# A change to a kernel

A Trainium2 kernel in Tile. Each change is traced through the code before it is run; then its result is given, and at the end why.

## The inputs

From the reference program:

~~~python
kernel_name = 'mk_recurrent_d1_jaxref_r2_9a3359'
_drawn_inputs = setup_inputs
def setup_inputs(seed: int=0):
    np.random.seed(seed)
    _w = jnp.asarray
    def _L0_attn_setup():
        import jax, jax.numpy as jnp
        import numpy as np
        D_MODEL = 512
        N_HEADS = 16
        D_K = D_MODEL // N_HEADS
        WINDOW = 256
        NEG_INF = -1e+30
        key = jax.random.key(seed)
        ks = jax.random.split(key, 9)
        d = D_MODEL
        scale = 0.02
        return {'x': jax.random.normal(ks[0], (1, 1024, d), dtype=jnp.float32), 'Wq': jax.random.normal(ks[1], (d, d), dtype=jnp.float32) * scale, 'bq': jax.random.normal(ks[2], (d,), dtype=jnp.float32) * scale, 'Wk': jax.random.normal(ks[3], (d, d), dtype=jnp.float32) * scale, 'bk': jax.random.normal(ks[4], (d,), dtype=jnp.float32) * scale, 'Wv': jax.random.normal(ks[5], (d, d), dtype=jnp.float32) * scale, 'bv': jax.random.normal(ks[6], (d,), dtype=jnp.float32) * scale, 'Wo': jax.random.normal(ks[7], (d, d), dtype=jnp.float32) * scale, 'bo': jax.random.normal(ks[8], (d,), dtype=jnp.float32) * scale}
    _L0_attn_in = _L0_attn_setup()
    def _L0_ffn_setup():
        import jax, jax.numpy as jnp
        import numpy as np
        MAX_VAL = 100.0
        key = jax.random.key(seed)
        k1, k2, k3 = jax.random.split(key, 3)
        B, S, D_IN, D_OUT = (4, 4096, 512, 512)
        x = jax.random.normal(k1, (B, S, D_IN), dtype=jnp.float32)
        weights = jax.random.normal(k2, (D_OUT, D_IN), dtype=jnp.float32)
        scale = jnp.ones((D_OUT,), dtype=jnp.float32)
        bias = jax.random.normal(k3, (D_OUT,), dtype=jnp.float32)
        return {'x': x, 'weights': weights, 'scale': scale, 'bias': bias}
    _L0_ffn_in = _L0_ffn_setup()
    _d = {'L0_attn_x': _L0_attn_in['x'], 'L0_attn_Wq': _L0_attn_in['Wq'], 'L0_attn_bq': _L0_attn_in['bq'], 'L0_attn_Wk': _L0_attn_in['Wk'], 'L0_attn_bk': _L0_attn_in['bk'], 'L0_attn_Wv': _L0_attn_in['Wv'], 'L0_attn_bv': _L0_attn_in['bv'], 'L0_attn_Wo': _L0_attn_in['Wo'], 'L0_attn_bo': _L0_attn_in['bo'], 'L0_ffn_weights': _L0_ffn_in['weights'], 'L0_ffn_scale': _L0_ffn_in['scale'], 'L0_ffn_bias': _L0_ffn_in['bias']}
    _x0 = _d['L0_attn_x']
    _d['L0_attn_x'] = jax.random.normal(jax.random.fold_in(jax.random.key(seed), 1), (8, 1024, 512), dtype=_x0.dtype)
    del _x0
    return _d
def setup_inputs(seed=0):
    import zlib
    import numpy as np
    out = dict(_drawn_inputs(seed))
    spreads = {'L0_ffn_scale': (1.0, 0.2)}
    factors = {'L0_attn_bq': 22.212, 'L0_attn_bk': 64.0, 'L0_ffn_bias': 3.253}
    for name, (base, spread) in spreads.items():
        noise = np.random.default_rng([zlib.crc32(name.encode()), seed]).standard_normal(out[name].shape)
        drawn = base * np.exp(spread * noise) if base else spread * noise
        out[name] = jnp.asarray(drawn.astype(out[name].dtype))
    for name, factor in factors.items():
        out[name] = (out[name] * factor).astype(out[name].dtype)
    return out
~~~

## The kernel

This version passes the check below. Parts that the changes do not touch are left out, as marked.

~~~python
import math
from contextlib import ExitStack
import concourse.bass as bass
import concourse.tile as tile
from concourse import mybir
from concourse.masks import make_identity
from concourse._compat import with_exitstack
F32 = mybir.dt.float32
F32R = mybir.dt.float32r
BF16 = mybir.dt.bfloat16
AF = mybir.ActivationFunctionType
ALU = mybir.AluOpType
AX = mybir.AxisListType
P = 128
B = 8
L = 1024
D = 512
H = 16
DK = D // H
WINDOW = 256
NT = L // P
NC = D // P
NH = P // DK
HALF = 512
# ... lines 25 to 57 left out
LAST = {1: 6, 0: 8}
TOTAL = {1: 0, 0: 7}
@with_exitstack
def tile_gated_window_attention(
    ctx: ExitStack,
    tc: tile.TileContext,
    x: bass.AP,
    wq: bass.AP,
    bq: bass.AP,
    wk: bass.AP,
    bk: bass.AP,
    wv: bass.AP,
    bv: bass.AP,
    wo: bass.AP,
    bo: bass.AP,
    fw: bass.AP,
    fscale: bass.AP,
    fbias: bass.AP,
    out: bass.AP,
):
    nc = tc.nc
    PSUM = bass.MemoryType.PSUM
    def pool(name, bufs, **kw):
        return ctx.enter_context(tc.tile_pool(name=name, bufs=bufs, **kw))
    const = pool("const", 1)
    xpool = pool("xpool", 5)
    xres = pool("xres", 3)
# ... lines 85 to 98 stand in the diff
    ctx.enter_context(tc.manual_schedule())
    def head_rows(h):
        return slice(h * DK, (h + 1) * DK)
    def bank(name, dtype=F32, n=512):
        return ps_t.tile([P, n], dtype, tag="bank", name=name)
    def temp(name):
        return tmp.tile([P, D], F32, tag="tmp", name=name)
    def tokens(a, b, it):
        return a[b].rearrange("(w m) d -> m w d", w=NW)[it * MT : (it + 1) * MT]
    xt = {}
    def load_x(b, it):
        where, tag = (vpool, "v") if (b, it // 4) == (0, 1) else (xpool, "x")
        t = where.tile([P, D], F32, tag=tag, name=f"x_{b}_{it}")
        nc.sync.dma_start(t, tokens(x, b, it))
        xt[b, it] = t
    staged = {}
    def fetch_weight(name, src, tiles, queue):
        staged[name] = [t[:, o, :] for t in tiles for o in range(t.shape[1])]
        n = D // len(tiles)
        for i, t in enumerate(tiles):
            queue.dma_start(t, src[i * n : (i + 1) * n, :].rearrange("(o p) d -> p o d", p=P))
    def chunks(where, tag, name):
        t = where.tile([P, NC, D], F32, tag=tag, name=name)
        return [t[:, 0:2, :], t[:, 2:4, :]]
    for it in range(4):
# ... lines 124 to 130 left out
    for it in range(4, NT):
# ... lines 132 to 135 left out
    rows = {}
# ... lines 137 to 139 left out
        rows[name] = t
    fetch_weight(
        "wo", wo,
        [heads.tile([P, 1, D], F32, tag="a0", name=f"wo_st_{o}") for o in range(NC)], nc.sync,
    )
    ident = const.tile([P, P], F32, name="ident")
# ... lines 146 to 153 left out
    after = const.tile([P, P], BF16, name="after")
# ... lines 155 to 173 left out
    class Work:
        def __init__(
            self, cost, run, split=None, edge=False, late=False, ready=None, turn=False,
            opens=False, closes=False, slow=False,
        ):
            self.cost, self.run, self.split = cost, run, split
            self.edge, self.late, self.turn = edge or turn, late, turn
            self.opens, self.closes, self.slow = opens, closes, closes and slow
            self.ready = ready or (lambda: True)
            self.early = False
    wT = {}
    copies = [0]
    def evacuate(dst, src):
        copies[0] += 1
        if copies[0] % 2:
            nc.vector.tensor_copy(dst, src)
        else:
            nc.scalar.copy(dst, src)
    def turn_weight(name):
        def turn(c):
            if c == 0:
                wT[name] = const.tile(
                    [P, NC, D], F32R if name == "fw" else F32, name=f"{name}T"
                )
            dst = wT[name]
            if name == "wk" and c % 2:
                ps = ps_a.tile([P, 512], F32, tag="av", name=f"wkT_{c}")
            else:
                ps = bank(f"{name}T_{c}")
            for o in range(NC):
                nc.tensor.transpose(
                    ps[:, o * P : (o + 1) * P], staged[name][o][:, c * P : (c + 1) * P], ident
                )
            if name == "fw":
# ... lines 208 to 220 stand in the diff
        mv, rstd, shift_by = {}, {}, {}
        def stats(i, it):
            if i == 0:
                mv[0] = small.tile([P, 4, 2], F32, tag="mv", name=f"mv_{b}_{half}")
            st = small.tile([P, 6], F32, tag="st", name=f"st_{b}_{it}")
            nc.vector.bn_stats(st, xt[b, it])
            nc.vector.bn_aggr(mv[0][:, i, :], st)
        def scale(lo=0, hi=4):
            if lo == 0:
                rstd[0] = small.tile([P, 4], F32, tag="rstd", name=f"rstd_{b}_{half}")
            r = rstd[0][:, lo:hi]
            nc.gpsimd.tensor_scalar(r, mv[0][:, lo:hi, 1], EPS, None, ALU.add)
# ... lines 233 to 235 left out
            shift_by[0] = small.tile([P, 4], F32, tag="nmr", name=f"nmr_{b}_{half}")
            scaled.add((b, half))
            nc.gpsimd.tensor_tensor(shift_by[0], mv[0][:, :, 0], rstd[0], ALU.mult)
            nc.gpsimd.tensor_scalar(shift_by[0], shift_by[0], -1.0, None, ALU.mult)
        def normalise(i, it):
            x = xt[b, it]
            normed.add((b, it))
            if b == 0:
                nc.vector.tensor_scalar(
                    x, x, mv[0][:, i, 0:1], rstd[0][:, i : i + 1], ALU.subtract, ALU.mult
# ... lines 246 to 250 left out
        def turn(i, it):
            if (b, half) not in xnT:
                xnT[b, half] = seq.tile([P, NC, HALF], F32, tag="xnT", name=f"xnT_{b}_{half}")
            turned.add((b, it))
            ps = bank(f"xnT_ps_{b}_{it}")
            x = xt.pop((b, it))
            normed.discard((b, it))
            for c in range(NC):
                nc.tensor.transpose(ps[:, c * P : (c + 1) * P], x[:, c * P : (c + 1) * P], ident)
            nc.scalar.copy(
                xnT[b, half][:, :, i * P : (i + 1) * P], ps.rearrange("p (c t) -> p c t", c=NC)
            )
# ... lines 263 to 268 left out
    def xn_cols(b, it):
        return xnT[b, it // 4][:, :, (it % 4) * P : (it % 4 + 1) * P]
    vt, qt, kt, gd = {}, {}, {}, {}
    def product(name, pairs, cost, after, ready=None, slow=False):
        hold = []
        n = len(pairs)
        def chunk(i, lo=0, hi=512):
            if i == 0 and lo == 0:
                hold.append(bank(name))
            lhsT, rhs = pairs[i]()
            for q in range(NH):
                cols = head_rows(q)
                nc.tensor.matmul(
                    hold[0][cols, lo:hi], lhsT=lhsT[:, cols], rhs=rhs[:, lo:hi],
                    start=(i == 0 and lo == 0), stop=(i == n - 1), skip_group_check=True,
                )
            if i == n - 1 and hi == 512:
                after(hold[0])
        def work(i):
            def piece(lo, hi, split=None):
                return Work(
                    (hi - lo) / 512 * cost, lambda: chunk(i, lo, hi), split, ready=ready,
                    opens=i == 0 and lo == 0, closes=i == n - 1 and hi == 512, slow=slow,
                )
            def split(part):
                at = min(max(64 * math.ceil(part / cost * 8 - 0.3), 192), 320)
# ... lines 295 to 311 stand in the diff
            if (b, g) not in into:
                into[b, g] = qk.tile([P, L], F32, tag=which, name=f"{which}_{b}_{g}")
            nc.scalar.activation(
                into[b, g][:, half * HALF : (half + 1) * HALF], ps, AF.Identity,
                bias=bias[:, g : g + 1], scale=1.0,
            )
        return product(
            f"{which}_ps_{b}_{g}_{half}",
            [
                (lambda c=c: (wT[w][:, c, g * P : (g + 1) * P], xnT[b, half][:, c, :]))
                for c in range(NC)
            ],
            0.86,
# ... lines 325 to 336 stand in the diff
            y[0] = temp(f"y_{b}_{it}")
            nc.vector.tensor_tensor(ps, ps, rows["fscale"], ALU.mult)
            nc.vector.tensor_tensor(y[0], ps, rows["fbias"], ALU.add)
            nc.gpsimd.tensor_scalar(y[0], y[0], MAX_VAL, -MAX_VAL, ALU.min, ALU.max)
        def squash():
            t[0] = temp(f"t_{b}_{it}")
            nc.scalar.activation(t[0], y[0], AF.Tanh, scale=0.5)
        def finish():
            nc.vector.scalar_tensor_tensor(t[0], t[0], 1.0, y[0], ALU.add, ALU.mult)
            if b not in gd:
                gd[b] = spill.tile([NT, P, D], F32, tag="g", name=f"g_{b}")
            nc.sync.dma_start(gd[b][it], t[0])
        squash = Work(0, squash, ready=lambda: 0 in y)
        finish = Work(0, finish, ready=lambda: 0 in t)
        hold = []
        def passes(i):
            if i == 0:
                hold.append(bank(f"y_ps_{b}_{it}"))
            for c in range(NC):
                nc.tensor.matmul(
                    hold[0], lhsT=part[i][:, c, :], rhs=wT["fw"][:, c, :],
# ... lines 358 to 363 stand in the diff
            passes(1)
        if plain:
            main = product(
                f"y_ps_{b}_{it}",
                [(lambda c=c: (xn_cols(b, it)[:, c, :], wT["fw"].bitcast(F32)[:, c, :]))
                 for c in range(NC)],
                0.86,
                after,
                slow=True,
            )
            return None, main, squash, finish
        halves = [
            Work(1.0, lambda: passes(0), edge=True, ready=lambda: bool(part), opens=True),
            Work(1.0, lambda: passes(1), ready=lambda: bool(hold), closes=True, slow=True),
        ]
        main = Work(
# ... lines 380 to 386 stand in the diff
    pm = const.tile([P, 2, NT, NH], F32, name="pm")
    nc.gpsimd.memset(pm, LOWEST)
    shift = {}
    def quad(name):
        return ps_q.tile([P, NH, 512], F32, tag="quad", name=name)
    def maxima_quad(b, g, n):
        sc = quad(f"s_{b}_{g}_{n}")
        at, fresh = 0, False
        for i, lo, hi in S_QUADS[n]:
            w = hi - lo
            if lo <= i * P < hi:
                for h in range(NH):
                    nc.tensor.matmul(
                        sc[:, h, at + w - P : at + w],
                        lhsT=place_of[head_rows(h), :],
                        rhs=after[head_rows(h), :],
                        start=not fresh,
                        stop=False,
                        skip_group_check=True,
                    )
                fresh = True
            at += w
        at = 0
        for i, lo, hi in S_QUADS[n]:
            w = hi - lo
            for h in range(NH):
                nc.tensor.matmul(
# ... lines 414 to 418 left out
                    skip_group_check=True,
# ... lines 420 to 422 left out
        at = 0
# ... lines 424 to 429 left out
    def shift_parts(half):
        its = slice(half * 4, half * 4 + 4)
        m = small.tile([P, 4, NH, 4], F32, tag="m", name="m", bufs=2)
        part = mt.rearrange("p i (h r) -> p i h r", h=NH)[:, its]
        both = pm.rearrange("p c i h -> p i h c")[:, its]
        def reduce(out, of, op=ALU.add, **kw):
# ... lines 436 to 445 left out
        ps = bank(f"mT_ps_{b}_{g}_{half}", BF16)
# ... lines 447 to 452 left out
        at, segs = 0, []
# ... lines 454 to 461 left out
        for k, (f, j, lo, w, at) in enumerate(segs):
# ... lines 463 to 472 left out
        for f, j, lo, w, at in segs:
# ... lines 474 to 483 left out
        for f, j, lo, w, at in segs:
# ... lines 485 to 502 left out
    aT = {}
    def attend_quad(b, g, n):
        segs, _ = segments(n)
        for k, (f, j, lo, w, at) in enumerate(segs):
# ... lines 507 to 509 left out
            for h in range(NH):
                nc.tensor.matmul(
# ... lines 512 to 516 left out
                    skip_group_check=True,
                )
    def add_probs(b, g, n):
        def add(f, m, lo, w, at):
            t, p = pts[b, g, TOTAL[f]], pts[b, g, m]
            n_at_once = max(HALF // w, 1)
            for h in range(0, NH, n_at_once):
                hs = slice(h, h + n_at_once)
                nc.gpsimd.tensor_tensor(
                    t[:, hs, lo : lo + w], t[:, hs, lo : lo + w], p[:, hs, at : at + w], ALU.add
                )
        for f, j, lo, w, at in segments(n)[0]:
# ... lines 529 to 536 left out
    def keep_sum(b, g, f, ps):
        aT[b, g, f] = heads.tile([P, HALF], F32, tag=f"a{f}", name=f"aT_{b}_{g}_{f}")
        nc.scalar.copy(aT[b, g, f], ps)
    def sum_keys(b, g, f):
        ps = bank(f"sum_{b}_{g}_{f}")
        for h in range(NH):
            nc.tensor.matmul(
# ... lines 544 to 548 left out
                skip_group_check=True,
            )
        keep_sum(b, g, f, ps)
    sums = {}
    def sum_quad(b, g, n):
        segs, _ = segments(n)
        for k, (f, j, lo, w, at) in enumerate(segs):
            first = n == FIRST[f]
            last = n == LAST[f] and all(s[0] != f for s in segs[k + 1 :])
            if first:
                sums[f] = bank(f"sum_{b}_{g}_{f}")
            for h in range(NH):
                nc.tensor.matmul(
                    sums[f][head_rows(h), lo : lo + w],
                    lhsT=ones,
                    rhs=pts[b, g, n][:, h, at : at + w],
                    start=first,
                    stop=last,
                    skip_group_check=True,
                )
            if last:
                keep_sum(b, g, f, sums[f])
# ... lines 571 to 582 stand in the diff
            nc.sync.dma_start(g, gd[b][it])
            xr = xres.tile([P, D], F32, tag="io", name=f"xb_{b}_{it}")
            nc.sync.dma_start(xr, tokens(x, b, it))
            back[it] = g, xr
        def after(ps):
            gb, xr = back.pop(it)
            s = temp(f"s_{b}_{it}")
            nc.vector.tensor_tensor(ps, ps, rows["bo"], ALU.add)
# ... lines 591 to 601 stand in the diff
        def ahead():
            nc.gpsimd.tensor_tensor(s, gb, rows["bo"], ALU.mult)
            nc.gpsimd.tensor_tensor(xr, xr, s, ALU.add)
        def rest():
            for part, queue in enumerate((nc.sync, nc.scalar)):
                at = slice(part * 256, part * 256 + 256)
                ps = bank(f"o_ps_{b}_{it}_{part}")
                for g in range(NC):
                    for h in range(NH):
                        cols = slice((it % 4) * P + h * DK, (it % 4) * P + (h + 1) * DK)
# ... lines 612 to 618 stand in the diff
                        )
                nc.vector.tensor_tensor(s[:, at], ps[:, 0:256], gb[:, at], ALU.mult)
                nc.vector.tensor_tensor(s[:, at], s[:, at], xr[:, at], ALU.add)
                queue.dma_start(tokens(out, b, it)[:, :, at], s[:, at])
        return ahead, rest
    def row_work():
        wide = []
        def spread():
            wide.append(temp("bvb").rearrange("p (c t) -> p c t", c=NC))
# ... lines 628 to 653 stand in the diff
        def __init__(self, at, main):
            self.at, self.main, self.head, self.tail = at, main, [], []
            self.early = False
        def work(self):
            def free(fns):
                return [fn if isinstance(fn, Work) else Work(0, fn) for fn in fns]
            works = free(self.head) + self.main + free(self.tail)
            for w in works:
# ... lines 662 to 667 stand in the diff
        for word in text.split():
            kind, number = word[0], word.strip("'")[1:]
            bb = b + word.count("'")
            i = len(blocks)
            if kind == "|":
                for block in blocks:
                    block.early = block.early or block.at == (b, g)
                continue
            if kind == "N":
                half = int(number)
                stats, scale, normalise, turn = norm_work(b + 1, half)
                for k in range(4):
                    done = lambda key=(b + 1, 4 * half + k): key in normed
                    there = lambda key=(b + 1, 4 * half + k): key in xt
                    link(
                        i - 5 + (2 + k // 2 if half else 0) + k // 2,
                        Work(0, stats[k], late=True, ready=there),
                    )
                    by = lambda key=(b + 1, half): key in scaled
                    link(i + half + max(1, k), Work(0, normalise[k], ready=by))
                    link(i + half + 2 + k, Work(0.5, turn[k], turn=True, ready=done))
                link(i - 2 + 2 * half, Work(0, scale, late=True, ready=there))
                continue
            if kind == "-":
# ... lines 692 to 707 stand in the diff
                    link(i - 3, split)
                later = 1 if b in (0, B - 1) else 0
                link(i + 2 + later, squash)
                link(i + 3 + later, finish)
            blocks.append(Block((b, g), main))
    for b in range(B):
        for g in range(NC):
            n0 = len(blocks)
            plan(b, g, (OPENING if b == 0 else STEADY if b + 1 < B else CLOSING)[g])
            if b + 1 == B:
                continue
            if g == 0:
                for it in range(4):
                    link(n0 + 1 + it, lambda b=b, it=it: load_x(b + 1, it))
            elif g == 1:
                for k in range(4):
                    ready = lambda key=(b + 1, k - 1): key[1] < 0 or key in turned
                    fn = lambda b=b, it=4 + k: load_x(b + 1, it)
                    link(n0 + 5 + k, Work(0, fn, ready=ready), True)
    for i, fn, tail in links:
        block = blocks[min(max(i, 0), len(blocks) - 1)]
        if isinstance(fn, Work) and fn.cost:
            block.main.insert(len(block.main) - 1, fn)
        elif tail or i >= len(blocks):
            block.tail.append(fn)
        else:
            block.head.append(fn)
    def beside(b, g):
        return [work for block in blocks if block.at == (b, g) for work in block.work()]
    class Beside:
        def __init__(self, work, own):
            self.work = list(work)
            self.own = list(own)
# ... lines 741 to 749 left out
        def fill(self, want, kept=None, early=False, turns=1):
            spent, edge, put_off = 0.0, [], []
            since, slow, next_open = 9.0, False, False
            while self.work:
# ... lines 754 to 789 left out
                if w.closes:
                    since, slow, next_open = 0.0, w.slow, False
# ... lines 792 to 815 left out
    for _ in range(24):
        nc.tensor.transpose(warm[:, 0:P], ident, ident)
    for fn in turn_weight("wk"):
        fn()
    ps = bank("bias_ps")
    nc.tensor.transpose(ps[:, 0 : 3 * NC], bias_r, ident[0 : 3 * NC, 0 : 3 * NC])
    nc.scalar.copy(bias_c, ps[:, 0 : 3 * NC])
    stats, scale, normalise, turn = norms[0]
# ... lines 824 to 829 left out
    for k in range(4):
        turn[k]()
    for w in heads_work(0, 0, 0, "k"):
        w.run()
# ... lines 834 to 838 left out
        scale(k, k + 2)
    for fn in turn_weight("wq"):
        fn()
    for w in heads_work(0, 0, 0, "q"):
        w.run()
    for k in range(4):
        norms[1][2][k]()
        norms[1][3][k]()
    for w in heads_work(0, 0, 1, "q"):
        w.run()
# ... lines 849 to 862 stand in the diff
        if n == 6:
            shift_parts(1)
        if n == NQ - 1:
            shift_parts(0)
        start.fill(start.share())
        if n == 7:
            shift_rows(0, 0, 1)
    start.fill(1e9)
    steps = [(b, g, n) for b in range(B) for g in range(NC) for n in range(NQ)]
    for s, (b, g, n) in enumerate(steps):
        last = (b, g) == (B - 1, NC - 1)
        nxt = None if last else (b, g + 1) if g + 1 < NC else (b + 1, 0)
        old = None if (b, g) == (0, 0) else (b, g - 1) if g else (b - 1, NC - 1)
        turn = {0: (b, g, 0), 7: (*nxt, 1) if nxt else None}.get(n)
        add = {LAST[1] + 2: None if last else (b, g, 1), 2: (*old, 0) if old else None}.get(n)
        now, kept = side(b, g), []
        mine = now.own[0]
        share = now.share()
        line = [now, side(*nxt)] if nxt else [now]
        def fill(want, kept=None, turns=1):
            spent = 0.0
            for one in line:
                if spent < want - 0.1:
                    spent += one.fill(want - spent, kept, one is not now, turns)
# ... lines 887 to 890 left out
        if s:
            attend_quad(*steps[s - 1])
            if last and n:
                sum_quad(*steps[s - 1])
            else:
                add_probs(*steps[s - 1])
        if add:
            sum_keys(*add)
            invert(*add, 0)
        if n == 0 and old is not None:
            invert(*old, 1, 2)
            invert(*old, 1, 3)
        first = nxt is not None and turn and now.closes_slowly(1.2 - mine)
# ... lines 904 to 912 stand in the diff
        if nxt is not None:
            maxima_quad(*nxt, n)
            if n == 6:
                shift_parts(1)
            if n == 8:
                shift_parts(0)
        if add:
            invert(*add, 1)
        if old is not None:
            if n == 0:
# ... lines 923 to 928 left out
        if last and n == LAST[1] + 1:
            for part in range(4):
                invert(b, g, 1, part)
            normalise_heads(b, g, 1)
        for w in kept:
            w.run()
# ... lines 935 to 940 left out
        if n == NQ - 1:
# ... lines 942 to 945 left out
            continue
        for w in behind[:2]:
            w.run()
        del behind[:2]
    b, g = B - 1, NC - 1
    attend_quad(b, g, NQ - 1)
    sum_quad(b, g, NQ - 1)
    units = {it: output_work(b, it) for it in range(NT)}
    order = (4, 5, 6, 7, 0, 1, 2, 3)
    units[4][0]()
    for i, it in enumerate(order):
        if i + 1 < NT:
            units[order[i + 1]][0]()
        if it < 4:
            invert(b, g, 0, it)
            normalise_heads(b, g, 0, it)
        if it == order[-1]:
            rest()
            continue
# ... lines 965 to 972 stand in the diff
    "L0_attn_bq",
    "L0_attn_Wk",
    "L0_attn_bk",
    "L0_attn_Wv",
    "L0_attn_bv",
    "L0_attn_Wo",
    "L0_attn_bo",
    "L0_ffn_weights",
    "L0_ffn_scale",
    "L0_ffn_bias",
]
_OUTS = [((B, L, D), "float32")]
def kernel(**inputs):
# ... lines 986 to 992 left out
    for name in _INS:
        a = _np.ascontiguousarray(inputs[name])
        arrays[f"in_{name}_dram"] = a
        args.append(
            nc.dram_tensor(
# ... lines 998 to 1000 left out
    for i, (shape, dtype) in enumerate(_OUTS):
        dt = _mybir.dt.from_np(_np.dtype(dtype))
        args.append(nc.dram_tensor(f"out_{i}_dram", shape, dt, kind="ExternalOutput").ap())
# ... lines 1004 to 1008 left out
~~~

## The check

Each version is built for the chip and then run in the instruction-level simulator with its race detector on. The run must end, and the outputs must be finite and agree with the reference within bounds. A version can fail by a data race, a semaphore race, a deadlock, NaN or inf, wrong values, a read of memory that it has not written, or a refusal by the build. The simulator fills memory that was never written with NaN and refuses most reads of bytes that still belong to an earlier tile. Tile gives a tile its slot at its first write; tiles of one tag take their slots in the order in which the code first writes them, while other ready work may be reordered; a deadlock over slots is found when the kernel is built.

## Change 1, to the kernel above

~~~diff
--- before.py
+++ after.py
@@ -85,14 +85,18 @@
     seq = pool("seq", 2)
     vpool = pool("vpool", 12)
     qk = pool("qk", 3)
-    heads = pool("heads", 6)
+    heads = pool("heads", 5)
     probs = pool("probs", 2)
     total = pool("total", 1)
     tmp = pool("tmp", 5)
     parts = pool("parts", 1)
+    raw = pool("raw", 3)
+    sums_p = pool("sums", 1)
+    wvo = pool("wvo", 1)
     rows_p = pool("rows", 1)
     small = pool("small", 4)
     spill = pool("spill", 2, space=bass.MemoryType.DRAM)
+    kept_w = pool("kept_w", 1, space=bass.MemoryType.DRAM)
     ps_q = pool("ps_q", 1, space=PSUM)
     ps_a = pool("ps_a", 2, space=PSUM)
     ps_t = pool("ps_t", 2, space=PSUM)
@@ -208,13 +212,61 @@
                 sg = temp(f"sign_{c}")
                 nc.vector.tensor_scalar(sg, ps, 0.0, 2.0, ALU.is_ge, ALU.mult)
                 nc.vector.tensor_scalar(dst[:, c, :], sg, -1.0, None, ALU.add)
-            elif name == "wo":
-                nc.scalar.mul(dst[:, c, :], ps, 0.5)
             elif name == "wk":
                 nc.scalar.copy(dst[:, c, :], ps)
             else:
                 evacuate(dst[:, c, :], ps)
         return [lambda c=c: turn(c) for c in range(NC)]
+    BLOCKS = ("A11", "A12", "A22", "S1", "S2", "S3", "S4")
+    wb, block_d = {}, {}
+    def wb_tile(name):
+        wb.update(name=None, turned=None, summed=False)
+        wb["tile"] = wvo.tile([P, len(BLOCKS), NC // 2, 256], F32, tag="w", name=f"{name}_blocks")
+        for i, block in enumerate(BLOCKS):
+            wb[block] = wb["tile"][:, i]
+    def a21_tile(name, where, tag):
+        t = where.tile([P, D], F32, tag=tag, name=name)
+        wb["A21"] = t.rearrange("p (c e) -> p c e", c=NC // 2)
+    def w_part(c, part):
+        return wb[("A11", "A21", "A12", "A22")[c // 2 * 2 + part]][:, c % 2, :]
+    def turn_blocks(name):
+        def turn(c):
+            if c == 0:
+                wb_tile(name)
+                a21_tile(f"{name}_a21", raw, "r")
+            ps = bank(f"{name}T_{c}")
+            for o in range(NC):
+                nc.tensor.transpose(
+                    ps[:, o * P : (o + 1) * P], staged[name][o][:, c * P : (c + 1) * P], ident
+                )
+            by = 0.5 if name == "wo" else 1.0
+            nc.scalar.mul(w_part(c, 0), ps[:, 0:256], by)
+            nc.vector.tensor_scalar(w_part(c, 1), ps[:, 256:512], by, None, ALU.mult)
+            wb["turned"] = c
+        return [lambda c=c: turn(c) for c in range(NC)]
+    def sum_blocks():
+        for out, a, b, op in (
+            ("S1", "A21", "A22", ALU.add),
+            ("S3", "A11", "A21", ALU.subtract),
+            ("S2", "S1", "A11", ALU.subtract),
+            ("S4", "A12", "S2", ALU.subtract),
+        ):
+            nc.vector.tensor_tensor(wb[out], wb[a], wb[b], op)
+        wb["summed"] = True
+    def keep_blocks(name):
+        n = len(BLOCKS)
+        block_d[name] = kept_w.tile([P, n + 1, D], F32, tag=name, name=f"{name}_d")
+        nc.sync.dma_start(block_d[name][:, 0:n, :], wb["tile"].rearrange("p n c e -> p n (c e)"))
+        nc.sync.dma_start(block_d[name][:, n, :], wb["A21"].rearrange("p c e -> p (c e)"))
+        wb["name"] = name
+    def load_blocks(name, last=False):
+        n = len(BLOCKS)
+        wb_tile(name)
+        nc.sync.dma_start(wb["tile"].rearrange("p n c e -> p n (c e)"), block_d[name][:, 0:n, :])
+        if last:
+            a21_tile("a21_last", xpool, "x")
+            nc.sync.dma_start(wb["A21"].rearrange("p c e -> p (c e)"), block_d[name][:, n, :])
+        wb["name"] = name
     xnT, scaled, normed, turned = {}, set(), set(), set()
     def norm_work(b, half):
         its = range(4 * half, 4 * half + 4)
@@ -295,17 +347,101 @@
                 return [piece(0, at), piece(at, 512)]
             return piece(0, 512, split)
         return [work(i) for i in range(n)]
-    def values_work(b, it):
-        def after(ps):
-            vt[b, it] = vpool.tile([P, D], F32, tag="v", name=f"v_{b}_{it}")
-            nc.scalar.copy(vt[b, it], ps)
-        return product(
-            f"v_ps_{b}_{it}",
-            [(lambda c=c: (xn_cols(b, it)[:, c, :], wT["wv"][:, c, :])) for c in range(NC)],
-            0.86,
-            after,
-            lambda: (b, it) in turned,
-        )
+    defer = [None]
+    def later(fn):
+        if defer[0] is None:
+            fn()
+        else:
+            defer[0].append(Work(0, fn))
+    def plus(out, a, b):
+        nc.vector.tensor_tensor(out, a, b, ALU.add)
+    class Pair:
+        def __init__(self, name, weights, x, there, close):
+            self.name, self.weights, self.x, self.there, self.close = name, weights, x, there, close
+            self.prepared = False
+            self.t, hold = {}, []
+            phases = (
+                (("X11", "A11"), ("X22", "S4")),
+                (("T2", "S2"), ("T3", "S3")),
+                (("T1", "S1"), ("T4", "A22")),
+                (("X21", "A12"),),
+            )
+            def matmul(k, part, c):
+                if part == 0 and c == 0:
+                    hold.append(bank(f"{name}_ps_{k}"))
+                lhs, rhs = phases[k][part]
+                for q in range(NH):
+                    cols = head_rows(q)
+                    nc.tensor.matmul(
+                        hold[k][cols, part * 256 : part * 256 + 256],
+                        lhsT=self.chunk(lhs, c)[:, cols], rhs=wb[rhs][:, c, :],
+                        start=(part == 0 and c == 0), stop=(c == 1), skip_group_check=True,
+                    )
+                if part + 1 == len(phases[k]) and c == 1:
+                    close(k, hold[k])
+            ready = lambda: self.prepared and wb["name"] == weights
+            atoms = [
+                Work(
+                    0.43, lambda k=k, part=part, c=c: matmul(k, part, c), ready=ready,
+                    opens=part == 0 and c == 0, closes=part + 1 == len(parts_k) and c == 1,
+                    slow=k == 3,
+                )
+                for k, parts_k in enumerate(phases)
+                for part in range(len(parts_k))
+                for c in range(2)
+            ]
+            self.halves = [atoms[:8], atoms[8:]]
+        def chunk(self, what, c):
+            t = self.t[what]
+            return t[c] if isinstance(t, list) else t[:, c, :]
+        def prepare(self):
+            t = self.t
+            t.update(self.x())
+            for i in range(1, 5):
+                t[f"T{i}"] = sums_p.tile([P, 2, P], F32, tag=f"t{i}", name=f"{self.name}_t{i}")
+            for out, a, b in (
+                ("T1", "X12", "X11"), ("T2", "X22", "T1"), ("T3", "X22", "X12"), ("T4", "X21", "T2"),
+            ):
+                if not isinstance(t[a], list):
+                    nc.vector.tensor_tensor(t[out], t[a], t[b], ALU.subtract)
+                    continue
+                for c in range(2):
+                    nc.vector.tensor_tensor(
+                        self.chunk(out, c), self.chunk(a, c), self.chunk(b, c), ALU.subtract
+                    )
+            self.prepared = True
+        def then_prepare(self, other):
+            self.halves[1].insert(4, Work(0, other.prepare, ready=other.there))
+    LO, HI = slice(0, 256), slice(256, 512)
+    def raw_copy(r, k, ps, name):
+        r[k] = raw.tile([P, D], F32, tag="r", name=f"{name}_r{k}")
+        nc.scalar.copy(r[k], ps)
+    def values_pair(b, i, j):
+        name = f"v_{b}_{i}"
+        r = {}
+        def x():
+            return {
+                f"X{d + 1}{n + 1}": xn_cols(b, it)[:, 2 * d : 2 * d + 2, :]
+                for d in range(2) for n, it in enumerate((i, j))
+            }
+        def first_sums():
+            plus(r[1][:, LO], r[0][:, LO], r[1][:, LO])
+            plus(r[1][:, HI], r[1][:, LO], r[1][:, HI])
+        def more_sums():
+            for it in (i, j):
+                vt[b, it] = vpool.tile([P, D], F32, tag="v", name=f"v_{b}_{it}")
+            plus(vt[b, i][:, HI], r[1][:, HI], r[2][:, HI])
+            plus(vt[b, j][:, HI], r[1][:, HI], r[2][:, LO])
+            plus(r[2][:, LO], r[1][:, LO], r[2][:, LO])
+            plus(vt[b, j][:, LO], r[2][:, LO], r[0][:, HI])
+        def close(k, ps):
+            if k < 3:
+                raw_copy(r, k, ps, name)
+                if k:
+                    later(first_sums if k == 1 else more_sums)
+            else:
+                plus(vt[b, i][:, LO], ps[:, LO], r[0][:, LO])
+        return Pair(name, "wv", x, lambda: (b, i) in turned and (b, j) in turned, close)
     def heads_work(b, g, half, which):
         w, bias, into = {"q": ("wq", bq_c, qt), "k": ("wk", bk_c, kt)}[which]
         def after(ps):
@@ -325,12 +461,14 @@
             after,
             lambda: all((b, half * 4 + i) in turned for i in range(4)),
         )
+    busy, gate_order = set(), []
     def gate_work(b, it, plain=False):
         part, y, t = {}, {}, {}
         def split():
+            busy.add(gate_order.pop(0))
             src = xn_cols(b, it)
             for i in range(2):
-                part[i] = parts.tile([P, NC, P], F32R, tag=f"x{i}", name=f"x{i}_{b}_{it}", bufs=2)
+                part[i] = parts.tile([P, NC, P], F32R, tag=f"x{i}", name=f"x{i}_{b}_{it}")
             nc.scalar.copy(part[0], src)
             nc.gpsimd.tensor_tensor(part[1], src, part[0].bitcast(F32), ALU.subtract)
         def after(ps):
@@ -358,6 +496,7 @@
                     start=(i == 0 and c == 0), stop=(i == 1 and c == NC - 1),
                 )
             if i:
+                busy.clear()
                 after(hold[0])
         def both():
             passes(0)
@@ -380,7 +519,10 @@
             2.0, both, lambda _: halves, edge=True, ready=lambda: bool(part),
             opens=True, closes=True, slow=True,
         )
-        split = Work(0, split, ready=lambda: (b, it) in turned)
+        gate_order.append((b, it))
+        split = Work(
+            0, split, ready=lambda: (b, it) in turned and not busy and gate_order[0] == (b, it)
+        )
         return split, [main], squash, finish
     mt = const.tile([P, NT, P], BF16, name="mt")
     nc.gpsimd.memset(mt, 0.0)
@@ -571,12 +713,62 @@
     def invert(b, g, f, part):
         r = aT[b, g, f][:, part * P : (part + 1) * P]
         nc.vector.reciprocal(r, r)
+    whole = set()
     def normalise_heads(b, g, f, part=None):
+        whole.add((b, g, f))
         cols = slice(0, HALF) if part is None else slice(part * P, (part + 1) * P)
         nc.vector.tensor_tensor(
             aT[b, g, f][:, cols], av[b, g, f][:, cols], aT[b, g, f][:, cols], ALU.mult
         )
     back = {}
+    x_in = x
+    def output_pair(b, i, j):
+        name = f"o_{b}_{i}"
+        f = i // 4
+        r, s, io = {}, {}, {}
+        def x():
+            def cols(d, it):
+                at = slice((it % 4) * P, (it % 4 + 1) * P)
+                return [aT[b, 2 * d + c, f][:, at] for c in range(2)]
+            return {f"X{d + 1}{n + 1}": cols(d, it) for d in range(2) for n, it in enumerate((i, j))}
+        def fetch(what, it):
+            io[what, it] = xres.tile([P, D], F32, tag="io", name=f"{what}_{b}_{it}")
+            nc.sync.dma_start(io[what, it], gd[b][it] if what == "gb" else tokens(x_in, b, it))
+        def first_fetch():
+            fetch("gb", j)
+            fetch("xb", j)
+            fetch("gb", i)
+        def finish(it):
+            nc.vector.tensor_tensor(s[it], s[it], io["gb", it], ALU.mult)
+            nc.gpsimd.tensor_tensor(s[it], s[it], io["xb", it], ALU.add)
+            nc.sync.dma_start(tokens(out, b, it), s[it])
+        def first_sums():
+            plus(r[1][:, LO], r[0][:, LO], r[1][:, LO])
+            both = r[0].rearrange("p (n e) -> p n e", n=2)
+            plus(both, both, rows["bo"][:, LO].unsqueeze(1).to_broadcast([P, 2, 256]))
+            plus(r[1][:, HI], r[1][:, LO], r[1][:, HI])
+            plus(r[1][:, HI], r[1][:, HI], rows["bo"][:, HI])
+        def more_sums():
+            for it in (j, i):
+                s[it] = temp(f"s_{b}_{it}")
+            plus(s[j][:, HI], r[1][:, HI], r[2][:, LO])
+            plus(r[2][:, LO], r[1][:, LO], r[2][:, LO])
+            plus(s[j][:, LO], r[2][:, LO], r[0][:, HI])
+            finish(j)
+            fetch("xb", i)
+            plus(s[i][:, HI], r[1][:, HI], r[2][:, HI])
+        def close(k, ps):
+            if k < 3:
+                raw_copy(r, k, ps, name)
+                if k:
+                    later(first_sums if k == 1 else more_sums)
+            else:
+                plus(s[i][:, LO], ps[:, LO], r[0][:, LO])
+                later(lambda: finish(i))
+        there = lambda: all((b, g, f) in whole for g in range(NC))
+        pair = Pair(name, "wo", x, there, close)
+        pair.halves[0].insert(0, Work(0, first_fetch))
+        return pair
     def output_work(b, it):
         def fetch():
             g = xres.tile([P, D], F32, tag="io", name=f"gb_{b}_{it}")
@@ -591,11 +783,22 @@
             nc.vector.tensor_tensor(s, ps, gb, ALU.mult)
             nc.gpsimd.tensor_tensor(s, s, xr, ALU.add)
             nc.sync.dma_start(tokens(out, b, it), s)
-        pairs = [
-            (lambda g=g: (aT[b, g, it // 4][:, (it % 4) * P : (it % 4 + 1) * P], wT["wo"][:, g, :]))
-            for g in range(NC)
-        ]
-        return fetch, product(f"o_ps_{b}_{it}", pairs, 0.86, after, lambda: it in back, True)
+        def matmuls():
+            ps = bank(f"o_ps_{b}_{it}")
+            for g in range(NC):
+                for part in range(2):
+                    for h in range(NH):
+                        cols = slice((it % 4) * P + h * DK, (it % 4) * P + (h + 1) * DK)
+                        nc.tensor.matmul(
+                            ps[head_rows(h), part * 256 : part * 256 + 256],
+                            lhsT=aT[b, g, it // 4][:, cols],
+                            rhs=w_part(g, part),
+                            start=(g == 0 and part == 0),
+                            stop=(g == NC - 1),
+                            skip_group_check=True,
+                        )
+            after(ps)
+        return fetch, matmuls
     def last_output(b, it):
         gb, xr = back.pop(it)
         s = temp(f"s_{b}_{it}")
@@ -612,7 +815,7 @@
                         nc.tensor.matmul(
                             ps[head_rows(h), 0:256],
                             lhsT=aT[b, g, it // 4][:, cols],
-                            rhs=wT["wo"][:, g, at],
+                            rhs=w_part(g, part),
                             start=(g == 0),
                             stop=(g == NC - 1),
                             skip_group_check=True,
@@ -628,26 +831,48 @@
             nc.vector.tensor_copy(wide[0], bv_c.unsqueeze(2).to_broadcast([P, NC, P]))
         def after(ps):
             nc.vector.scalar_tensor_tensor(rows["bo"], rows["bo"], 0.5, ps, ALU.mult, ALU.add)
-        return spread, product(
-            "bo_ps", [(lambda c=c: (wide[0][:, c, :], wT["wo"][:, c, :])) for c in range(NC)], 0.86, after,
-            lambda: bool(wide), True,
+        hold = []
+        def chunk(c):
+            if c == 0:
+                hold.append(bank("bo_ps"))
+            for part in range(2):
+                for q in range(NH):
+                    cols = head_rows(q)
+                    nc.tensor.matmul(
+                        hold[0][cols, part * 256 : part * 256 + 256],
+                        lhsT=wide[0][:, c, cols], rhs=w_part(c, part),
+                        start=(c == 0 and part == 0), stop=(c == NC - 1), skip_group_check=True,
+                    )
+            if c == NC - 1:
+                after(hold[0])
+        there = lambda: wb["turned"] == NC - 1
+        return (
+            [Work(0, spread, ready=there), Work(0, sum_blocks, ready=there)]
+            + [
+                Work(
+                    0.86, lambda c=c: chunk(c), ready=lambda: bool(wide),
+                    opens=c == 0, closes=c == NC - 1, slow=True,
+                )
+                for c in range(NC)
+            ]
+            + [Work(0, lambda: keep_blocks("wo"), ready=lambda: wb["summed"])]
         )
     STEADY = (
-        "V4 G2 V5 q20 | V7 G3 V6 k20 q21 G4 k21",
-        "O4 G5 O5 | q30 N0 k30 O6 q31 G6 k31 G7",
-        "N1 O7 O0 | O1 k00' V0' q00' O2 O3 q01'",
-        "k01' V1' | q11' G0' V2' k10' G1' V3' k11' q10'",
+        "V45 G2 q20 | V67 Lo G3 k20 q21 G4 k21",
+        "O45 G5 O67 | q30 N0 k30 q31 G6 k31 N1 G7",
+        "O01 O23 Lv | k00' q00' k01' q01'",
+        "V01' q11' | G0' V23' k10' G1' k11' q10'",
     )
     OPENING = (
-        "V2 G0 V3 V4 G1 V5 V7 V6 G2 k20 q21 k21",
-        "G3 q20 q30 N0 k30 | G4 q31 G5 k31 G6 V0'",
-        "G7 N1 V1' | k00' q00' W0 V2' W1 V3' W2 q01' W3",
-        "k01' G0' R | q11' k10' G1' k11' q10'",
+        "V23 G0 V45 | V67 G1 k20 G2 q21 k21",
+        "G3 W0 q20 W1 G4 q30 W2 N0 k30 W3 | R G5 q31 Lv N1 G6 k31",
+        "G7 V01' | k00' q00' k01' q01'",
+        "q11' G0' V23' | k10' G1' k11' q10'",
     )
     CLOSING = (
-        "V4 V5 | q20 V7 V6 k20 q21 k21",
-        "O4 O5 | q30 k30 O6 q31 O7 k31",
-        "H2 O0 H3 O1 H4 O2 H5 O3 H6 H7 |",
+        "V45 V67 Lo | q20 k20 q21 k21",
+        "O45 | q30 k30 O67 q31 k31",
+        "H2 O01 H3 O23 H4 H5 H6 H7 |",
         "-",
     )
     class Block:
@@ -662,6 +887,7 @@
                 w.early = self.early
             return works
     blocks, links = [], []
+    pairs = [values_pair(0, 0, 1)]
     def link(i, fn, tail=False):
         links.append((i, fn, tail))
     def plan(b, g, text):
@@ -692,16 +918,25 @@
                 main = []
             elif kind in "qk":
                 main = heads_work(bb, int(number[0]), int(number[1]), kind)
-            elif kind == "V":
-                main = values_work(bb, int(number))
+            elif kind in "VO":
+                it, jt = (int(n) for n in number)
+                pair = values_pair(bb, it, jt) if kind == "V" else output_pair(b - 1, it, jt)
+                pairs[-1].then_prepare(pair)
+                pairs.append(pair)
+                blocks.append(Block((b, g), pair.halves[0]))
+                main = pair.halves[1]
+            elif kind == "L":
+                blocks[-1].main.append(
+                    Work(
+                        0, lambda name=f"w{number}": load_blocks(name, b + 1 == B),
+                        ready=lambda name=f"w{number}": name in block_d,
+                    )
+                )
+                continue
             elif kind == "W":
-                main = [Work(0.5, turn_weight("wo")[int(number)], edge=True)]
+                main = [Work(0.5, turn_blocks("wo")[int(number)], edge=True)]
             elif kind == "R":
-                spread, main = row_work()
-                link(i - 3, spread)
-            elif kind == "O":
-                fetch, main = output_work(b - 1, int(number))
-                link(i - 1, fetch)
+                main = row_work()
             else:
                 split, main, squash, finish = gate_work(bb, int(number), kind == "H")
                 if split is not None:
@@ -849,14 +1084,14 @@
     def woven(works, turns):
         turns = [Work(0.5, fn) for fn in turns]
         return works[:2] + turns[:1] + works[2:] + turns[1:]
-    wv_turns, fw_turns = turn_weight("wv"), turn_weight("fw")
+    wv_turns, fw_turns = turn_blocks("wv"), turn_weight("fw")
     start = heads_work(0, 0, 1, "k")
     start += woven(heads_work(0, 1, 1, "q"), wv_turns[:2])
     start += woven(heads_work(0, 1, 0, "k"), wv_turns[2:])
-    start += values_work(0, 0)
+    start += [Work(0, sum_blocks), Work(0, lambda: keep_blocks("wv")), Work(0, pairs[0].prepare)]
     start += woven(heads_work(0, 1, 1, "k"), fw_turns[:2])
     start += woven(heads_work(0, 1, 0, "q"), fw_turns[2:])
-    start += values_work(0, 1)
+    start += pairs[0].halves[0] + pairs[0].halves[1]
     start = Beside(start, [0] * NQ)
     for n in range(NQ):
         maxima_quad(0, 0, n)
@@ -904,9 +1139,11 @@
         if first:
             shift_rows(*turn)
         want = max(1.2 - mine, 0.0) if nxt else share
+        defer[0] = kept
         spent = fill(want, kept, 0)
         if nxt and spent < want - 0.5:
             spent += fill(want - spent, kept)
+        defer[0] = None
         share -= spent
         if turn and not first:
             shift_rows(*turn)
@@ -965,8 +1202,7 @@
         if it == order[-2]:
             ahead, rest = last_output(b, order[-1])
             ahead()
-        for w in units[it][1]:
-            w.run()
+        units[it][1]()
 _INS = [
     "L0_attn_x",
     "L0_attn_Wq",
~~~

### Trace

1. The hunks, in order.
- Pools: `heads` 6→5. New `raw` (3), `sums` (1) and `wvo` (1) in SBUF, and `kept_w` in DRAM.
- `turn_weight` loses its "wo" branch. `turn_blocks`, `sum_blocks` and `load_blocks` fill one shared seven-block weight tile, plus A21; `keep_blocks` stores them in DRAM.
- `values_work` becomes `Pair`/`values_pair`: seven half-width products in four banks, tiles t1..t4, raw tiles r0..r2, and a `defer` list.
- `gate_work`: the `parts` tiles drop from `bufs=2` to the pool's 1, gated by `busy`/`gate_order`.
- `whole`, `output_pair`, a reworked `output_work`, `last_output` reading `w_part`, and a chunked `row_work`.
- New plans, parsing of V, O, L, W and R, the start list, the deferral around two `fill` calls, and the final loop.

2. Space. Per partition, `heads` gives back 2 tags × 2 KiB = 4 KiB. `parts` gives back 2 × 2 KiB = 4 KiB. `wT["wv"]` and `wT["wo"]` give back 2 × 8 KiB = 16 KiB. The additions are raw 3 × 2 = 6 KiB, sums 4 × 1 = 4 KiB and wvo 7 × 2 × 256 × 4 B = 14 KiB. That is 24 KiB freed and 24 KiB taken, so the growth is zero.

3. Is the seven-product algebra right? `w_part` names A[output half][contraction half]; X is [contraction half][token tile]. r0 = (A11·X11, S4·X22), r1 = (S2·T2, S3·T3), r2 = (S1·T1, A22·T4), and the last bank is A12·X21. With T4 = X21 − T2, the sums are:
- i LO = P1 + P2
- i HI = U3 + A22·T4
- j HI = U3 + S1·T1
- j LO = U2 + S1·T1 + S4·X22

These are Winograd's forms. In `output_pair`, bo is added once to each of the four quarters: r0 LO and HI, and r1 LO and HI, the last of these after r1 HI was formed from the unbiased U2. The values close.

4. PSUM flags. `start=(part == 0 and c == 0)` runs per quadrant. By the Trainium skill's PSUM page, that first matmul clears the written bits over the whole bank for its quadrant, so part 1's first matmul overwrites and c=1 adds. The last phase reads only `ps[:, LO]`, which was written. Each vector sum takes at most one PSUM operand, and the GpSimd add in `finish` is SBUF only. Legal.

5. Who writes wb before each read? wv: `turn_blocks`, `sum_blocks`, `keep_blocks` (sets the name), then atoms gated by `wb["name"] == weights`. wo: W0 in OPENING g=1 comes after V67 in g=0. Lv follows R, whose last work is `keep_blocks("wo")`. In CLOSING, Lo also loads A21 into `xpool`, and the final `w_part` reads need it. Both DRAM tiles are written before they are loaded. Closed in listed order.

6. t1..t4 with one slot each: `then_prepare` inserts the next prepare at index 4 of the second half, so after the last T1/T4 matmul. Phase 3 uses X21 only. raw: A21 holds one of three slots until `keep_blocks` has read it, which comes before r2 of the first pair. Closed.

7. Deferral: can phase 3 close before `more_sums` has made `vt[b, i]`? In a fill of up to 1.2, three 0.43 atoms can fit, and then the key would be missing. Lines 754 to 789, which decide the pacing after a close, are left out. This stays open as a risk.

8. `parts`: split waits for `not busy`, and `busy.clear()` follows the second pass. One tile set is live at a time, so it closes.

9. xnT in STEADY g=1: N0's first turn is linked at i+2, the G6 block, after k30 at i. The last reads of the old half 0 precede it. N1's first turn lands at O23's first half, after G7. Closed.

10. `heads` tag a0 with five slots. `add` at n=2 calls `sum_keys` on `old` with f=0, so aT(b,g,0) is first written at step (b,g+1,2). The sequence is aT(b-1,0..3,0), aT(b,0,0), then aT(b,1,0) at (b,2,2). That sixth tile needs the slot of aT(b-1,0,0). Its last readers are O23's prepare and O23's phase 0, which multiplies X11. With six slots the need came one group later, at (b,3,2).

11. STEADY g=2 begins "O01 O23". O01 costs 14 × 0.43 = 6.02, and O23's first two atoms bring it to 6.9. The group holds about 12 + 4 × 3.44 + 2 = 28 over nine steps, near 3.1 a step, so about 6.2 by the end of n=1, plus any early work. Tight but reachable.

12. CLOSING g=2 is "H2 O01 H3 O23 H4 ...". Ahead of O23 stand 3.44 + 6.02 + 3.44 = 12.9. The group totals 6 × 3.44 + 12 = 32.7, or 3.6 a step, so about 7 to 9 is issued when (7,2,2) reaches `sum_keys`. "|" marks all of it early, but `line` draws on the next group only where the current one falls short, and g=1 holds about 26 of mostly ready work. `share` itself is in left-out lines.

13. If O23 is still unissued there, `nc.scalar.copy(aT[b, g, f], ps)` waits for a slot whose release needs later TensorE work. `tc.manual_schedule()` keeps ScalarE's instructions in the order written, so the `raw_copy` of O01's phases sits behind it. With two "bank" slots, TensorE then cannot open further phases and never reaches O23. That is a cycle.

14. OPENING: the four `wo_st` tiles share a0; W0..W3 lie in g=1, before (0,2,2). Tag a1: aT(b,1,1) comes at (b,1,8), after O67's phase 0 in both plans. Both close.

15. Ranking: the slot cycle on a0 in the last batch comes first, found when the kernel is built, subject to the unseen pacing. The missing key of step 7 is possible. Arithmetic, PSUM flags and space all close. The forecast is a deadlock over the fifth `heads` slot, with a pass still plausible if early filling pulls O23 forward.

Verdict before the run: it deadlocks (chance of passing: 42 in 100).

### Result

The version deadlocked.

~~~text
DeadlockException: Deadlock detected!
Tile q_1_1_2892 (needed by I-2893, InstActivation from kernel.py::450) is waiting for a slot of tag 'q' of pool 'qk' (bufs=3); all of that tag's slots are held by q_0_2_1481, q_0_3_1811, q_1_0_2643.
Tile mT_ps_0_3_1_2899 (needed by I-2900, InstMatmult from kernel.py::590) is waiting for a slot of tag 'bank' of pool 'ps_t' (bufs=2); all of that tag's slots are held by q_ps_1_1_1_2814, y_ps_1_0_2894.
If the tiles on a line above must be live at the same time, raise bufs= for their tag or give some of them another tag.
  line 1240, in kernel: with _tile.TileContext(nc) as tc:
~~~

## Trying a fix

The build stops on two slot waits that close a circle. `q_1_1` waits for one of three `q` slots, held by `q_0_2`, `q_0_3` and `q_1_0`. `mT_ps_0_3_1`, issued at step (0,2,7), waits for one of two banks, held by `q_ps_1_1_1` and by `y_ps_1_0`, whose second pass comes later on TensorE. `q_0_2` is likely still read by scores of group (0,2) behind that wait. The change moved `q11'` in front of the bar in OPENING's last plan. The parser marks every block before a bar `early`, so group (0,2) pulled in the query product for group (1,1), a fourth live tile. Before the change `q11'` stood behind the bar. A repair has to keep it in group 3, when `q_0_2` is finished. Moving the bar does this without a fourth 4 KiB slot. STEADY's last plan has the same slip.

~~~diff
--- before.py
+++ after.py
@@ -862,5 +862,5 @@
         "O45 G5 O67 | q30 N0 k30 q31 G6 k31 N1 G7",
         "O01 O23 Lv | k00' q00' k01' q01'",
-        "V01' q11' | G0' V23' k10' G1' k11' q10'",
+        "V01' | q11' G0' V23' k10' G1' k11' q10'",
     )
     OPENING = (
@@ -868,5 +868,5 @@
         "G3 W0 q20 W1 G4 q30 W2 N0 k30 W3 | R G5 q31 Lv N1 G6 k31",
         "G7 V01' | k00' q00' k01' q01'",
-        "q11' G0' V23' | k10' G1' k11' q10'",
+        "| q11' G0' V23' k10' G1' k11' q10'",
     )
     CLOSING = (
~~~

With `q11'` behind the bar, group 2 cannot issue it, so three `q` slots suffice and `q_ps_1_1_1` no longer holds a bank at (0,2,7). Block order and space stay as they were. Group 2 has less early work, which should be harmless. The main risk is what this stop hid: the fifth `a0` slot of `heads`, needed at (b,2,2) before O23 may have been issued, above all in CLOSING. That keeps a second deadlock about as likely as a pass. Chance of passing: 46 in 100.

The patched version deadlocked.

~~~text
DeadlockException: Deadlock detected!
Tile t_7_7_23586 (needed by I-23587, InstActivation from kernel.py::481) is waiting for a slot of tag 'tmp' of pool 'tmp' (bufs=5); all of that tag's slots are held by t_7_5_23582, t_7_6_23584, y_7_5_23225, y_7_6_23296, y_7_7_23382.
Tile t_7_3_3_23616 (needed by I-23617, InstMatmult from kernel.py::607) is waiting for a slot of tag 'quad' of pool 'ps_q' (bufs=1); all of that tag's slots are held by t_7_3_2_23588.
If the tiles on a line above must be live at the same time, raise bufs= for their tag or give some of them another tag.
  line 1240, in kernel: with _tile.TileContext(nc) as tc:
~~~

### A second try, on top of the first

The first fault is gone: the build now reaches group (7,3), and another stop that it hid shows. `t_7_7` waits for one of five `tmp` slots, held by `y_7_5`, `y_7_6`, `y_7_7`, `t_7_5` and `t_7_6`. Three tanh outputs follow without a `finish`. The change's CLOSING plan puts H4 to H7 in a row before "-". With `later = 1`, H5's squash falls into the "-" block, and those of H6 and H7 are clamped to its tail. The last group's deferred fill takes the whole share, so likely all three squashes are kept while each `finish` still finds no `t`. The blocked ScalarE then holds quad `t_7_3_2`. A repair must squash H5 in group 2. Dropping the extra block of delay for the last batch does that, without another 2 KiB slot or moving O23.

~~~diff
--- before.py
+++ after.py
@@ -942,5 +942,5 @@
                 if split is not None:
                     link(i - 3, split)
-                later = 1 if b in (0, B - 1) else 0
+                later = 1 if b == 0 else 0
                 link(i + 2 + later, squash)
                 link(i + 3 + later, finish)
~~~

H5's squash moves to H7's block in group 2, and its `finish` heads the "-" block before the squashes of H6 and H7. Even with both of those deferred together, `y_7_6`, `y_7_7`, `t_7_5`, `t_7_6` and `t_7_7` make five, which fits. Space is unchanged. The risks are an earlier squash crowding `tmp` beside the output tiles in group 2, and a later slot wait or a wrong value that no run has reached yet, as the build stopped before simulation. Chance of passing: 62 in 100.

The patched version passed the check.

The build, both deadlocks gone, and the simulator check pass; the version was not run on a chip. The patch cures both faults. It gives up early issue of `G0' V23'` in OPENING and of STEADY's `q11'`, a move no run tested alone. "A repair must squash H5 in group 2" is too strong: `finish` before the later squashes would do. That squashes were kept guesses at left-out lines. `q20` in OPENING and STEADY and `q30` in OPENING still stand before bars, as they did before the change; a place before a bar is a fault only if the early fill reaches the product while its tag is full.

## Why change 1 failed

A product marked early may run one group ahead. Where it does, its destination tag needs a slot besides those of all tiles that hold one there, those already written for a later group included, or its evacuation waits, and the wait becomes a cycle if the last reads stand behind it. `qk = pool("qk", 3)` gives `q_1_1` no such slot in group (0,2). Before the change the bar kept `q11'` in group 3, by which time the tile of group (0,2) was finished.

The second rule concerns `tmp`: a `squash` takes a slot, and only its `finish` frees the slot of `y`. With three `y` tiles live, two more slots remain, so one `finish` must precede the third `squash`. The old CLOSING string had O3 between H5 and H6. H5's squash then fell in H7's block of group 2, even with `later = 1`, and its `finish` headed the last block. The change closed that gap; `later = 0` restores the same two places.

On a chip. The build stops while the instructions are being ordered, so no program exists and nothing reaches a chip.

The trace in hindsight. The deadlock was forecast for a wrong cause. Steps 10 to 13 blame tag a0 in the last batch, and step 15's "The slot cycle on a0 in the last batch comes first" is false: the reported cycle lies in OPENING. No step counted the q tiles, or the `tmp` tiles at the end of CLOSING, though step 13 did describe the right shape: an evacuation waits for a slot while two banks fill.

The patched version keeps five `heads` slots and leaves O23 behind 12.9 of work, and it passed, so the pacing guessed in step 12 did not bring the cycle about. Step 7's doubt also rested on left-out pacing. The patched version adds no guard there, and no missing key appeared.

Step 3 is wrong in one detail that does not change its conclusion. The code never adds bo to r1 LO: `first_sums` adds it to both halves of r0 and to r1 HI, and r1 HI carries it into the HI quarters of both tiles. A bias on r1 LO would have counted bo twice in j LO.

To carry over. When a schedule string lets products run early, in the preceding group, count for each destination tag the tiles that hold a slot there, those already written for a later group included, against its bufs. Then check whether a product that cannot be evacuated leaves a PSUM slot for the work that would free it. Where steps are linked by block offsets, recount the offsets at the end of the string, where they are clamped together.
